# A change to a kernel

A Trainium2 kernel in raw Bass. Each change is traced through the code before it is run; then its result is given, and at the end why.

## The inputs

From the reference program:

~~~python
kernel_name = 'mk_gnn_preln_d2_gnn_r8_4a5d30'
~~~

The reference program's inputs, by name, type and shape:

~~~text
x: float32 [6250, 256]
src: int32 [106250]
dst: int32 [106250]
edge_attr_4: float32 [106250, 4]
edge_attr_8: float32 [106250, 8]
node_vec1: float32 [6250, 1]
L0_gnn_W_sc0: float32 [64, 64]
L0_gnn_W_sc1: float32 [64, 64]
L0_gnn_W_lin1_0: float32 [64, 64]
L0_gnn_W_lin1_1: float32 [64, 64]
L0_gnn_fc_w0: float32 [8, 64]
L0_gnn_fc_w1: float32 [64, 256]
L0_gnn_W_lin2_0: float32 [128, 64]
L0_gnn_W_lin2_1: float32 [128, 64]
L1_gnn_W0: float32 [256, 256]
L1_gnn_al0: float32 [4, 64]
L1_gnn_ar0: float32 [4, 64]
L1_gnn_b0: float32 [256]
L1_gnn_W1: float32 [256, 256]
L1_gnn_al1: float32 [4, 64]
L1_gnn_ar1: float32 [4, 64]
L1_gnn_b1: float32 [256]
~~~

## The kernel

This version passes the check below. Parts that the changes do not touch are left out, as marked.

~~~python
from contextlib import ExitStack
import concourse.bass as bass
from concourse import mybir
F32 = mybir.dt.float32
I32 = mybir.dt.int32
ACT = mybir.ActivationFunctionType
ALU = mybir.AluOpType
AX = mybir.AxisListType
P = 128
N = 6250
E = 106250
D = 256
MUL = 64
HEADS = 4
HF = D // HEADS
NBAS = 8
RN = 64
G = 8
GE = G * P
NG = -(-E // GE)
# ... lines 21 to 23 left out
NB = 4
TW = NW // NB
# ... lines 26 to 32 left out
VT = QV * VP
QT = VT // 4
REAL = NPB - 1
MIN_QUADS, MAX_QUADS = -(-NG // 4), -(-(NG + N // TW) // 4)
TR = G * HEADS
LANES = HEADS * (G + 1)
SCRATCH = 9476
ZW = D + 2 * HEADS
PLACES = NB * TW + G * TW + NW
# ... lines 42 to 51 left out
def allocate(nc, ctx, io):
# ... lines 53 to 55 left out
    def sb(name, shape, dt=F32):
        return ctx.enter_context(nc.sbuf_tensor(name, shape, dt))
# ... lines 58 to 63 left out
    m.z_rows = [dram(f"z_rows{l}", (NC, ZW)) for l in range(2)]
# ... lines 65 to 76 left out
    m.first = sb("first", [P, NG, NB + 1])
    m.pick_cols = sb("pick_cols", [P, 2 * NW])
    m.quarters = sb("quarters", [P, NB])
# ... lines 80 to 88 left out
    m.wz = [sb(f"wz{l}", [P, 2, ZW]) for l in range(2)]
# ... lines 90 to 109 left out
def load_rest(eng, m, last_quad):
    first = eng.value_load(m.tab[0:1, bass.ds(last_quad + (3 * VT + 1 + QT), 1)], min_val=0, max_val=REAL - 1)
    lead = eng.value_load(m.tab[0:1, bass.ds(last_quad + (3 * VT + 1 + 2 * QT), 1)], min_val=1, max_val=MAX_QUADS)
    return first, lead
# ... lines 114 to 126 left out
def front_stage(nc, m):
    io = m.io
    V = nc.vector
    with ExitStack() as ctx:
        def sem(name):
            return m.sems.enter_context(nc.semaphore("fr_" + name))
        def ps(name):
            return ctx.enter_context(nc.psum_tensor("fr_" + name, [P, 512], F32))
# ... lines 135 to 144 left out
        b.rows = [part(P, PAIRS) for _ in range(ROW_SLOTS)]
# ... lines 146 to 151 left out
        ends = part(1, 2 * NG, I32)
        first_i = part(1, NTILES, I32)
        last_i = part(1, NTILES, I32)
        first_f = part(1, NB * NG)
        spans = part(1, NB * NG)
# ... lines 157 to 182 left out
        ps_rows, ps_first = ps("rows"), ps("first")
# ... lines 184 to 188 left out
        (s_bn, s_mv, s_sd, s_rs, s_nm, s_rz, s_h, s_h_pool, s_pT, s_hT, s_pO, s_rows, s_skip) = [
            sem(n) for n in ("bn", "mv", "sd", "rs", "nm", "rz", "h", "h_pool", "pT", "hT", "pO", "rows", "skip")]
        (s_ends, s_edges, s_dstrows, s_lin1, s_nvec, s_w, s_zero, s_blank, s_ident, s_iota, s_lanes, s_heads, s_sel, s_dve, s_pairs,
         s_first, s_places, s_bc, s_tab, s_tabback, s_flags, s_attT, s_att_wT, s_att, s_att_out) = [
            sem(n) for n in ("ends", "edges", "dstrows", "lin1", "nvec", "weights", "zeroed", "blank", "ident", "iota", "lanes",
                             "heads", "sel", "dve", "pairs", "first", "places", "rows_broadcast", "table_stored", "table_loaded",
# ... lines 195 to 199 left out
        def _(sp):
# ... lines 201 to 207 left out
            def first_layer():
                sp.wait_ge(s_zero, 1)
                for c in range(2):
                    for half in range(2):
                        rows = slice(half * MUL, half * MUL + MUL)
                        at = half * MUL
                        scalar_part = c == 0 and half == 0
                        sp.dma_start(m.lin1[rows, c, at:at + MUL],
                                     io["W_lin1_0" if scalar_part else "W_lin1_1"]).then_inc(s_lin1, 16)
                        sp.dma_start(m.lin1[rows, c, 2 * MUL + at:2 * MUL + at + MUL],
# ... lines 218 to 272 left out
            def store(n):
                sp.wait_ge(s_rows, 2 * n + 2)
                r = n % ROW_SLOTS
                sp.dma_start(pairs_of(m.h_rows, n), b.rows[r]).then_inc(st_rows[r], 16)
# ... lines 277 to 282 left out
            sp.dma_start(ends, io["dst_ends"]).then_inc(s_ends, 16)
# ... lines 284 to 302 left out
        def _(pool):
# ... lines 304 to 312 left out
            def lanes():
                nc.gpsimd.iota(m.drop[:], [[-1, TW]], base=0, channel_multiplier=1, allow_small_or_imprecise_dtypes=True)
                nc.gpsimd.memset(m.perm[:], 0.0)
                nc.gpsimd.memset(m.lane_sel[:], 0.0)
                nc.gpsimd.memset(m.fac_mask[:], 0.0)
                nc.gpsimd.memset(m.headsel[:], 0.0).then_inc(s_lanes, 1)
                pool.wait_ge(s_lanes, 1)
                sel = m.headsel[:, :, :].rearrange("h c (a f) -> h (c a) f", a=2)
                nc.gpsimd.affine_select(out=sel, in_=sel, compare_op=ALU.not_equal, fill=1.0, base=0,
                                        pattern=[[-1, HEADS], [0, HF]], channel_multiplier=1)
                fwd, bwd = [m.perm[:, k * LANES:(k + 1) * LANES].rearrange("r (h e) -> r h e", h=HEADS) for k in range(2)]
                for entries, lane, tiles in ((fwd[:, :, 1:G + 1], 0, G), (fwd[:, :, 0], G, 0),
                                             (bwd[:, :, 0:G], 1, G), (bwd[:, :, G], G, 0)):
                    nc.gpsimd.affine_select(out=entries, in_=entries, compare_op=ALU.not_equal, fill=1.0, base=-lane,
                                            pattern=[[-(G + 1), HEADS]] + ([[-1, tiles]] if tiles else []),
                                            channel_multiplier=1)
                EACH = LANES // HEADS
                spread = m.lane_sel[:, 0:P].rearrange("r (a f) -> r a f", a=2)
                half = m.fac_mask[:, 0:2]
                nc.gpsimd.affine_select(out=spread, in_=spread, compare_op=ALU.not_equal, fill=1.0, base=0,
                                        pattern=[[-EACH, 2], [0, HF]], channel_multiplier=1)
                nc.gpsimd.affine_select(out=half, in_=half, compare_op=ALU.is_ge, fill=LOW, base=0,
                                        pattern=[[-2 * EACH, 2]], channel_multiplier=1).then_inc(s_lanes, 1)
                pool.wait_ge(s_lanes, 2)
                nc.gpsimd.affine_select(out=spread, in_=spread, compare_op=ALU.not_equal, fill=1.0, base=-2 * EACH,
                                        pattern=[[-EACH, 2], [0, HF]], channel_multiplier=1)
                nc.gpsimd.affine_select(out=half, in_=half, compare_op=ALU.is_ge, fill=LOW, base=2 * EACH - 1,
                                        pattern=[[2 * EACH, 2]], channel_multiplier=-1)
                nc.gpsimd.affine_select(out=m.lane_sel[:, P:], in_=m.lane_sel[:, P:], compare_op=ALU.not_equal,
                                        fill=1.0, base=0, pattern=[[-EACH, HEADS]], channel_multiplier=1).then_inc(s_lanes, 1)
# ... lines 343 to 377 left out
            for n in range(NPB + 0):
                if n < NPB:
                    hidden(n)
                if n == 1:
                    lanes()
# ... lines 383 to 389 left out
        def _(pe):
# ... lines 391 to 399 left out
            def first_places():
                pe.wait_ge(s_dve, FIRST_DONE)
                nc.tensor.matmul(ps_first[:, 0:NB * NG], ones_lhs, first_f, start=True, stop=True).then_inc(s_first, 1)
# ... lines 403 to 464 left out
        def _(dve):
# ... lines 466 to 489 left out
            def skip(n, t):
# ... lines 491 to 494 left out
                V.scalar_tensor_tensor(sk[:, t, 0:MUL], pO[n % 2][t][:, D:D + MUL], zc, sk[:, t, 0:MUL], ALU.mult, ALU.add)
                V.scalar_tensor_tensor(
                    sk[:, t, MUL:D].rearrange("p (v c) -> p v c", c=3),
                    pO[n % 2][t][:, D + MUL:2 * D].rearrange("p (c v) -> p v c", c=3), zc,
                    sk[:, t, MUL:D].rearrange("p (v c) -> p v c", c=3), ALU.mult, ALU.add).then_inc(s_skip, 1)
# ... lines 500 to 505 left out
            def step_counts():
                dve.wait_ge(s_ends, 48)
                done(V.tensor_copy(first_f, first_i[:, 0::2]))
                marks["first"] = count[0]
                done(V.tensor_tensor(spans, last_i[:, 1::2], first_i[:, 0::2], ALU.subtract))
                done(V.tensor_reduce(widest, spans.rearrange("o (g k) -> o g k", k=NB), AX.X, ALU.max))
                V.tensor_scalar(wide, widest, float(TW), None, ALU.is_ge)
                done(V.tensor_tensor(span, ends[:, NG:2 * NG], ends[:, 0:NG], ALU.subtract))
# ... lines 514 to 517 left out
                done(V.scalar_tensor_tensor(wins, wins, 1.0, span7, ALU.add, ALU.add))
                done(V.tensor_tensor_scan(incl, ones_row, wins, 0.0, ALU.mult, ALU.add))
                V.tensor_tensor(rows3[:, 0:NG], incl, wins, ALU.subtract)
                done(V.tensor_scalar(rows3[:, 2 * NG:3 * NG], wide, float(TW - NW), float(NW), ALU.mult, ALU.add))
                done(V.tensor_tensor(rows3[:, NG:2 * NG], rows3[:, 0:NG], rows3[:, 2 * NG:3 * NG], ALU.mult))
                done(V.tensor_tensor(rows3[:, NG:2 * NG], ends[:, 0:NG], rows3[:, NG:2 * NG], ALU.subtract))
                marks["rows"] = count[0]
                done(V.tensor_copy(total[:, 0:1], incl[:, NG - 1:NG]))
                done(V.tensor_scalar(total[:, 0:1], total[:, 0:1], 3.0, None, ALU.add))
                done(V.tensor_scalar(total[:, 1:2], total[:, 0:1], -4.0, None, ALU.add))
                V.tensor_scalar(m.nsteps[:, :], total, 2, None, ALU.arith_shift_right)
            def lane_places():
                dve.wait_ge(s_lanes, 2)
                done(V.tensor_reduce(m.lane_low[:], m.perm[:, 0:LANES:G + 1], AX.X, ALU.add))
                V.tensor_scalar(m.lane_low[:], m.lane_low[:], -LOW, LOW, ALU.mult, ALU.add)
            def node_places():
# ... lines 534 to 537 left out
                V.tensor_scalar(m.quarters[:], m.cols[:, 0:NB], quarter[:, 1:2], None, ALU.is_equal)
# ... lines 539 to 541 left out
            def table():
# ... lines 543 to 551 left out
                done(V.tensor_reduce(cnt, h, AX.X, ALU.add))
                done(V.tensor_scalar(group, cnt, -1.0, None, ALU.add))
# ... lines 554 to 558 left out
                done(V.tensor_reduce(both, h2, AX.X, ALU.add))
                done(V.tensor_tensor(at, vcol, width, ALU.mult))
                done(V.tensor_tensor(at, at, base, ALU.add))
# ... lines 562 to 589 left out
            def block_places():
                dve.wait_ge(s_tabback, 64)
                block_of, first, lead = [m.tab[:, 3 * VT + 1 + k * QT:3 * VT + 1 + (k + 1) * QT] for k in range(3)]
# ... lines 593 to 597 left out
                done(V.tensor_tensor_scan(done_by[:, 1:QT + 1], quad_ones, final, 0.0, ALU.add, ALU.min))
                V.tensor_copy(first, done_by[:, 1:QT + 1])
                V.scalar_tensor_tensor(lead, gcols[0:1, 0:QT], 1.0, done_by[:, 1:QT + 1], ALU.add, ALU.subtract)
                done(V.tensor_tensor(final, done_by[:, 1:QT + 1], done_by[:, 0:QT], ALU.subtract))
                done(V.scalar_tensor_tensor(final, done_by[:, 1:QT + 1], -float(NPB), final, ALU.add, ALU.mult))
                done(V.tensor_scalar(block_of, final, float(REAL), None, ALU.add))
# ... lines 604 to 633 left out
            assert (marks["first"], marks["rows"], marks["table"], marks["flags"]) == (
                FIRST_DONE, ROWS_DONE, TABLE_DONE, FLAGS_DONE), marks
        @block.scalar
        def _(act):
# ... lines 638 to 655 left out
            def rows(n, t):
# ... lines 657 to 661 left out
                nc.scalar.activation(tile(b.rows[r])[:, t, :], pO[n % 2][t][:, 0:D], ACT.Copy, scale=zs).then_inc(s_rows, 1)
            def edge_places():
                act.wait_ge(s_first, 1)
                nc.scalar.copy(m.first[:, :, 0:NB], ps_first[:, 0:NB * NG].rearrange("p (g j) -> p g j", j=NB))
                for j in range(NB):
                    at = slice(j * TW, (j + 1) * TW)
                    ins = nc.scalar.copy(m.first[at, :, NB], ps_first[at, j:NB * NG:NB])
# ... lines 669 to 674 left out
            def att_weights(l):
                act.wait_ge(s_att, l + 1)
                at = 2 * l * 2 * HEADS
                nc.scalar.copy(m.wz[l][:, :, D:ZW],
                               ps_rows[:, at:at + 4 * HEADS].rearrange("p (c j) -> p c j", c=2)).then_inc(s_att_out, 1)
            for n in range(NPB + 3):
# ... lines 681 to 685 left out
                if n >= 3:
                    rows(n - 3, 0)
                    rows(n - 3, 1)
# ... lines 689 to 704 left out
STAGED = G + NB + 1
# ... lines 706 to 709 left out
def stage_places(nc, act, m, v, g, staged, columns, staged_ready):
    first = load_columns(act, m, v)
    minus_base = m.minus_base[:, bass.ds(v, 1)]
    nc.scalar.activation(staged[:, 0:G], m.dst[:, bass.ds(g * G, G)], ACT.Identity, bias=minus_base)
    nc.scalar.activation(staged[:, G:STAGED], m.first[:, bass.ds(g, 1), :].rearrange("p o k -> p (o k)"), ACT.Relu,
                         bias=minus_base)
    nc.scalar.copy(columns, m.pick_cols[:, bass.ds(first, NW)]).then_inc(staged_ready, 1)
def places_of(rec):
    a, b = NB * TW, NB * TW + G * TW
# ... lines 719 to 721 left out
def one_hot(hot, k):
    at = ((k % 2) * NB + k // 2) * TW
    return hot[:, at:at + TW]
def conv_stage(nc, m):
    V = nc.vector
    UNIT = 4
    BLOCKS = 8
    with ExitStack() as ctx:
        def sem(name):
            return m.sems.enter_context(nc.semaphore("ce_" + name))
# ... lines 732 to 760 left out
        node.rows = part(2 * ZW, slots=1)[0]
# ... lines 762 to 765 left out
        ps_part = ctx.enter_context(nc.psum_tensor("ce_part", [P, BLOCKS * MUL], F32))
# ... lines 767 to 771 left out
        second.x, second.hT, second.rows = xg[0][:, 0:2 * D], xg[1][:, 0:2 * PB], xg[2][:, 0:2 * ZW]
# ... lines 773 to 779 left out
        x_in, y_in, s_pX, s_x1, s_bn, s_mv, s_sd, s_rs, s_nm, s_h, s_pT, s_hT, s_pZ, s_rows, st_x1, st_hT, st_rows, dve_go = [
            sem("node_" + n) for n in ("x_in", "y", "pX", "x1", "bn", "mv", "sd", "rs", "nm", "h", "pT", "hT", "pZ", "rows",
# ... lines 782 to 791 left out
        def _(sp):
# ... lines 793 to 812 left out
            def store_rows(n, k, b=node):
                sp.wait_ge(s_rows, k * 2 + 4)
                sp.dma_start(rows_of(m.z_rows[0], n), tile(b.rows, ZW)).then_inc(st_rows, 16)
# ... lines 816 to 838 left out
            first, lead = load_rest(sp, m, last_quad)
# ... lines 840 to 842 left out
            with sp.Fori(first, REAL, 2) as n:
# ... lines 844 to 852 left out
        def _(act):
# ... lines 854 to 878 left out
            def rows(k, t):
# ... lines 880 to 882 left out
                nc.scalar.copy(node.rows[:, t * ZW:(t + 1) * ZW], ps_node[:, 0:ZW]).then_inc(s_rows, 1)
            def last_rows(k, t, b):
# ... lines 885 to 887 left out
                nc.scalar.copy(b.rows[:, t * ZW:(t + 1) * ZW], b.tables[t][:, 0:ZW]).then_inc(s_rows, 1)
            def step(quad, r, ahead):
# ... lines 890 to 895 left out
                nc.scalar.copy(sums, ps_part[:, :]).then_inc(sums_ready, 1)
# ... lines 897 to 900 left out
                if r == 3:
                    rows(quad, 1)
                if ahead >= 4:
                    stage(v + 4, r)
                if r == 2:
                    rows(quad, 0)
# ... lines 907 to 910 left out
            first, lead = load_rest(act, m, last_quad)
            with act.Fori(first, REAL, 2) as n:
# ... lines 913 to 939 left out
        def _(pe):
# ... lines 941 to 944 left out
            def weights(v, u, q):
# ... lines 946 to 948 left out
                for a in range(2):
                    for half in range(2):
                        rows = slice(half * RN, half * RN + RN)
                        col = (2 * a + q) * P
                        ins = nc.tensor.matmul(ps_w[q][:, 2 * half + a, :, :].rearrange("p k f -> p (k f)"),
                                               hidT[u][rows, col:col + P], m.fc1[rows, :], start=True, stop=True)
                ins.then_inc(w_ready, 1)
            def tile_sums(v, u, q):
# ... lines 957 to 960 left out
                for c in range(4):
                    for j in range(NB):
                        blocks = msg[q][:, j * BLOCKS * MUL:(j + 1) * BLOCKS * MUL].rearrange("p (b f) -> p b f", b=BLOCKS)
                        out = ps_part[j * TW:(j + 1) * TW, :].rearrange("p (b f) -> p b f", b=BLOCKS)
                        at = ((q * NB + j) * 4 + c) * TW
# ... lines 966 to 999 left out
            def table(k, t):
# ... lines 1001 to 1003 left out
                for c in range(2):
                    ins = nc.tensor.matmul(ps_node[:, 0:ZW], node.hT[:, c * PB + t * P:c * PB + (t + 1) * P],
                                           m.wz[0][:, c, :], start=(c == 0), stop=(c == 1))
                ins.then_inc(s_pZ, 1)
            def last_table(k, t, b):
                pe.wait_ge(s_hT, k + 1)
                for c in range(2):
                    ins = nc.tensor.matmul(b.tables[t][:, 0:ZW], b.hT[:, c * PB + t * P:c * PB + (t + 1) * P],
# ... lines 1012 to 1040 left out
            first, lead = load_rest(pe, m, last_quad)
            with pe.Fori(first, REAL, 2) as n:
# ... lines 1043 to 1052 left out
        def _(dve):
# ... lines 1054 to 1067 left out
            def one_hots(v, r, stored):
# ... lines 1069 to 1072 left out
                tiles = staged[r][:, 0:G].rearrange("p (j t) -> p j t", j=NB)
                beyond = staged[r][:, G:G + NB].rearrange("p (j o) -> p j o", o=1)
                V.tensor_tensor(rel.rearrange("p (q j) -> p j q", j=NB), tiles, beyond.broadcast_to([P, NB, 2]), ALU.subtract
                                ).then_inc(rel_ready, 1)
                V.tensor_tensor(selT[u].rearrange("p (j n) -> p j n", j=NB),
                                m.drop[:, :].rearrange("p (o n) -> p o n", o=1).broadcast_to([P, NB, TW]),
                                beyond.broadcast_to([P, NB, TW]), ALU.is_equal)
# ... lines 1080 to 1084 left out
            def node_picks(v, r):
                V.tensor_scalar(pick[r % 2], columns[r], staged[r][:, G + NB:STAGED], None, ALU.is_equal).then_inc(pick_ready, 1)
# ... lines 1087 to 1097 left out
            def add_window(v):
# ... lines 1099 to 1102 left out
                V.tensor_tensor(cols, cols, ps_sum[:, :, :], ALU.add).then_inc(added, 1)
# ... lines 1104 to 1113 left out
            def state(n, k, loaded, b=node):
# ... lines 1115 to 1117 left out
                for t in range(2):
                    zc = m.nvec[:, bass.ds(n * 2 + t, 1)]
                    V.scalar_tensor_tensor(x[:, t, 0:MUL], b.ps[:, t * D:t * D + MUL], zc, x[:, t, 0:MUL],
                                           ALU.mult, ALU.add)
                    ins = V.scalar_tensor_tensor(
                        x[:, t, MUL:D].rearrange("p (v c) -> p v c", c=3),
                        b.ps[:, t * D + MUL:(t + 1) * D].rearrange("p (c v) -> p v c", c=3), zc,
                        x[:, t, MUL:D].rearrange("p (v c) -> p v c", c=3), ALU.mult, ALU.add)
# ... lines 1126 to 1163 left out
            dve.sem_inc(s_pT, 1)
            dve.sem_inc(msg_ready, UNIT)
            V.memset(ps_sum[:], 0.0).then_inc(added, 1)
            one_hots(0, 0, None)
            node_picks(0, 0)
            scaled_one_hots(0, 0)
            all_steps(dve, last_quad, step)
            add_window(last_quad * 4 + 3)
            first, lead = load_rest(dve, m, last_quad)
            with dve.Fori(first, REAL, 2) as n:
                k = n + lead
                take_sums(n, k, last_quad * 4 + 6)
                take_sums(n + 1, k + 1, last_quad * 4 + 6, second)
                clear_sums(n, k)
                clear_sums(n + 1, k + 1)
                state(n, k, k * 16 + 32)
                state(n + 1, k + 1, k * 16 + 32, second)
                scales(k)
                scales(k + 1, second)
def gat_stage(nc, m, layer):
    V = nc.vector
    with ExitStack() as ctx:
        def sem(name):
            return m.sems.enter_context(nc.semaphore(f"ge{layer}_" + name))
        def sb(name, shape, dt=F32):
            return ctx.enter_context(nc.sbuf_tensor(f"ge{layer}_" + name, shape, dt))
        def ps(name, shape):
            return ctx.enter_context(nc.psum_tensor(f"ge{layer}_" + name, shape, F32))
        free, free_scratch = [3 * NC], [0]
        def part(width, parts=P):
            a = m.nodes[0:parts, free[0]:free[0] + width]
            free[0] += width
            assert free[0] <= 5 * NC
            return a
        def scratch(width, parts=P):
            a = m.scratch[0:parts, free_scratch[0]:free_scratch[0] + width]
            free_scratch[0] += width
            assert free_scratch[0] <= SCRATCH
            return a
        zg = [part(G * ZW) for r in range(4)]
        rec = [scratch(PLACES) for r in range(4)]
        selT, hot, pick = [list(a) for a in zip(*[places_of(a) for a in rec])]
        hotT = scratch(2 * P)
        idx = [scratch(G).bitcast(I32) for r in range(4)]
        erw = [scratch(HEADS) for r in range(4)]
        er4 = scratch(NB * HEADS)
        sums = scratch(D + HEADS)
        seg = [scratch(P + 1, LANES) for u in range(2)]
        run = [scratch(2 * LANES, 1) for u in range(2)]
        state = scratch(2 * LANES, 1)
        ends = scratch(2 * P, LANES)
        start_at = scratch(1, LANES)
        top = scratch(P, LANES)
        raw = scratch(TR)
        score = [scratch(LANES) for u in range(2)]
        diff = [scratch(LANES) for u in range(2)]
        node = Mem()
        node.x, node.h, node.hT, node.skip = [part(2 * PB) for _ in range(4)]
        node.rows = part(2 * ZW)
        node.den = part(PB, HEADS)
        node.zero = part(1)
        fd = [sb(f"fd{u}", [LANES, 1]) for u in range(2)]
        fac = [sb(f"fac{u}", [LANES, 3]) for u in range(2)]
        ps_eT = ps("eT", [LANES, 512])
        ps_hotT = ps("hotT", [P, 512])
        ps_er = ps("er", [P, 512])
        ps_node = ps("node", [P, 512])
        ps_runs = ps("runs", [P, 512])
        ps_part = ps("part", [P, 512])
        ps_sum = [ps(f"sum{u}", [P, 512]) for u in range(2)]
        second = Mem()
        second.x, second.h, second.hT, second.skip = [zg[0][:, i * 2 * PB:(i + 1) * 2 * PB] for i in range(4)]
        second.rows = zg[1][:, 0:2 * ZW]
        second.den = zg[1][0:HEADS, 2 * ZW:2 * ZW + PB]
        node.ps, second.ps = ps_node, ps_er
        node.tables, second.tables = [ps_node, ps_hotT], [ps_er, ps_runs]
        FAC = 3 * NW
        eT = ps_eT[:, 0:P]
        lv = ps_runs[0:1, 0:2 * LANES]
# ... lines 1243 to 1248 stand in the diff
        ROWS = 2 if layer == 0 else 1
        er_in = [sem(f"er_in{r}") for r in range(4)]
        rec_in = [sem(f"places_in{r}") for r in range(4)]
        seg_in = [sem(f"seg_in{u}") for u in range(2)]
        got = [sem(f"gathered{r}") for r in range(4)]
        (sp_done, pe_go, idx_ready, pool_go, hotT_ps, hotT_ready, er4_ps, er4_ready,
         er_ready, raw_ready, score_ready, eT_ready, ends_ready, lv_ready, state_ready, ini_ready, init_ready, fwd_ready,
         max_ready, maxT_ready, diff_ready, ex_ready, rows_scaled, rows_act_ready, half_summed, part_summed, sums_ready, scaled,
         summed, added) = [
            sem(n) for n in ("sp_done", "pe_go", "idx_ready", "pool_go", "hotT_ps", "hotT_ready", "er4_ps", "er4_ready", "er_ready", "raw_ready", "score_ready",
                             "eT_ready", "ends_ready", "lv_ready", "state_ready", "ini_ready", "init_ready", "fwd_ready",
                             "max_ready", "maxT_ready", "diff_ready", "ex_ready", "rows_scaled", "rows_act_ready",
                             "half_summed", "part_summed", "sums_ready", "scaled", "summed", "added")]
        block = ctx.enter_context(nc.Block())
        def lanes(a):
            return a.rearrange("p (h e) -> p e h", h=HEADS)[:, 0:G, :]
        def numerators(r):
            return zg[r].rearrange("p (k w) -> p k w", w=ZW)[:, :, D:D + HEADS]
        def head_rows(r, k, h):
            at = k * ZW + h * HF
            return zg[r][:, at:at + HF]
        @block.sync
        def _(sp):
            last_quad = load_last_quad(sp, m)
            def load_er(v, r):
                base = load_base(sp, m, v)
                sp.dma_start(erw[r], m.z_rows[layer][bass.ds(base, NW), D + HEADS:ZW]).then_inc(er_in[r], 16)
            def load_places(v, r):
                sp.dma_start(rec[r], places_row(m, v)).then_inc(rec_in[r], 16)
            def load_seg(v, u):
                g = load_group(sp, m, v)
                sp.dma_start(seg[u], m.tile_flags[bass.ds(g * LANES, LANES), :]).then_inc(seg_in[u], 16)
                sp.dma_start(run[u], m.run_flags[bass.ds(g, 1), :]).then_inc(seg_in[u], 16)
            def load_x(n, k):
                sp.wait_ge(s_hT, k + 1)
                sp.dma_start(node.x, m.hT[layer][bass.ds(n, 1), :, :].rearrange("o p n -> (o p) n")).then_inc(x_in, 16)
            def load_skip(n, k):
                sp.wait_ge(s_rows, k + 1)
                sp.dma_start(tile(node.skip), rows_of(m.x1_rows, n)).then_inc(skip_in, 16)
            def load_second(n, k):
                sp.wait_ge(s_den, k)
                sp.dma_start(second.x, m.hT[layer][bass.ds(n, 1), :, :].rearrange("o p n -> (o p) n")).then_inc(x_in, 16)
                if layer == 1:
                    sp.dma_start(tile(second.skip), rows_of(m.x1_rows, n)).then_inc(skip_in, 16)
            def store_hT(n, k, b=node):
                sp.wait_ge(s_hT, k + 2)
                sp.dma_start(m.hT[1][bass.ds(n, 1), :, :].rearrange("o p n -> (o p) n"), b.hT).then_inc(st_hT, 16)
            def store_rows(n, k, b=node):
                sp.wait_ge(s_rows, k * ROWS + 2 * ROWS)
                if layer == 0:
                    sp.dma_start(rows_of(m.z_rows[1], n), tile(b.rows, ZW)).then_inc(st_rows, 16)
                else:
                    sp.dma_start(rows_of(m.io["out"], n), tile(b.rows)).then_inc(st_rows, 16)
            for r in range(3):
                load_places(r, r)
            for r in range(4):
                load_er(r, r)
            for u in range(2):
                load_seg(u, u)
            slot = Mem()
            def step(quad, r, ahead):
                v = quad * 4 + r
                if r == 0:
                    slot.n = load_block(sp, m, quad)
                    load_x(slot.n, quad)
                    if layer == 1:
                        load_skip(slot.n, quad)
                if ahead >= 3:
                    sp.wait_ge(summed, v + 1)
                    load_places(v + 3, (r + 3) % 4)
                if ahead >= 4:
                    sp.wait_ge(er4_ps, v + 1)
                    load_er(v + 4, r)
                if ahead >= 2:
                    sp.wait_ge(diff_ready, v + 1)
                    load_seg(v + 2, r % 2)
                if r == 2 and layer == 0:
                    store_hT(slot.n, quad)
                if r == 3:
                    store_rows(slot.n, quad)
            sp.sem_inc(s_hT, 1)
            sp.sem_inc(s_rows, ROWS)
            sp.sem_inc(st_hT, 16)
            sp.sem_inc(st_rows, 16)
            all_steps(sp, last_quad, step)
            first, lead = load_rest(sp, m, last_quad)
            for r in range(4):
                sp.wait_ge(er_in[r], last_quad * 16 + 16)
                sp.wait_ge(rec_in[r], last_quad * 16 + 16).then_inc(sp_done, 1)
            for u in range(2):
                sp.wait_ge(seg_in[u], last_quad * 64 + 64).then_inc(sp_done, 1)
            with sp.Fori(first, REAL, 2) as n:
                k = n + lead
                load_x(n, k)
                if layer == 1:
                    load_skip(n, k)
                load_second(n + 1, k + 1)
                for part_of in (store_hT, store_rows) if layer == 0 else (store_rows,):
                    part_of(n, k)
                    part_of(n + 1, k + 1, second)
                for st in (st_hT, st_rows) if layer == 0 else (st_rows,):
                    sp.wait_ge(st, k * 16 + 48).then_inc(sp_done, 1)
        @block.scalar
        def _(act):
            last_quad = load_last_quad(act, m)
            def copy_hotT(v):
                act.wait_ge(hotT_ps, v + 1)
                nc.scalar.copy(hotT, ps_hotT[:, 0:2 * P]).then_inc(hotT_ready, 1)
            def exponential(k, b=node):
                act.wait_ge(s_v, k + 1)
                nc.scalar.activation(b.h, b.x, ACT.Relu, scale=-1.0).then_inc(s_neg, 1)
                act.wait_ge(s_neg, k + 1)
                nc.scalar.activation(b.h, b.h, ACT.Exp, scale=-1.0).then_inc(s_ex, 1)
                act.wait_ge(s_ex, k + 1)
                nc.scalar.activation(b.ps[:, :], b.h, ACT.Copy, bias=-1.0).then_inc(s_em, 1)
            def rows(k, t):
                act.wait_ge(s_pZ, k * 2 + (t + 1))
                if t == 0:
                    act.wait_ge(st_rows, k * 16 + 16)
                nc.scalar.copy(node.rows[:, t * ZW:(t + 1) * ZW], ps_node[:, 0:ZW]).then_inc(s_rows, 1)
            def last_rows(k, t, b):
                act.wait_ge(s_pZ, k * 2 + (t + 1))
                if t == 0 and b is node:
                    act.wait_ge(st_rows, k * 16 + 16)
                nc.scalar.copy(b.rows[:, t * ZW:(t + 1) * ZW], b.tables[t][:, 0:ZW]).then_inc(s_rows, 1)
            for r in range(4):
                stage_sources(nc, act, m, r, idx[r], idx_ready)
            for v in range(2):
# ... lines 1377 to 1382 stand in the diff
            def step(quad, r, ahead):
                v = quad * 4 + r
                u = r % 2
                if ahead >= 2:
                    copy_hotT(v + 2)
                if ahead >= 4:
                    stage_sources(nc, act, m, v + 4, idx[r], idx_ready)
                act.wait_ge(ex_ready, v * 2 + 2)
                for k in range(1, G, 2):
                    for h in range(HEADS):
                        at = k * ZW + D + h
                        ins = nc.scalar.activation(head_rows(r, k, h), head_rows(r, k, h), ACT.Copy,
                                                   scale=zg[r][:, at:at + 1])
                ins.then_inc(rows_act_ready, 1)
                act.wait_ge(part_summed, v + 5)
                act.wait_ge(summed, v + 1)
                nc.scalar.copy(sums, ps_part[:, 0:D + HEADS]).then_inc(sums_ready, 1)
                if ahead >= 1:
                    exponentials(v + 1, (r + 1) % 4, 1 - u)
                if r == 1:
                    exponential(quad)
                if r >= 2 and layer == 0:
                    rows(quad, r - 2)
            all_steps(act, last_quad, step)
            first, lead = load_rest(act, m, last_quad)
            with act.Fori(first, REAL, 2) as n:
                k = n + lead
                exponential(k)
                exponential(k + 1, second)
                if layer == 0:
                    for t in range(2):
                        last_rows(k, t, node)
                    for t in range(2):
                        last_rows(k + 1, t, second)
        @block.gpsimd
        def _(pool):
            last_quad = load_last_quad(pool, m)
            def step(quad, r, ahead):
                v = quad * 4 + r
                pool.wait_ge(idx_ready, v + 1).then_inc(pool_go, 1)
                for q, released in ((0, half_summed), (1, part_summed)):
                    pool.wait_ge(released, v + 1).then_inc(pool_go, 1)
                    for k in range(q, G, 2):
                        nc.gpsimd.indirect_dma_start(
                            zg[r][:, k * ZW:(k + 1) * ZW], None, m.z_rows[layer],
                            bass.IndirectOffsetOnAxis(ap=idx[r][:, k:k + 1], axis=0)).then_inc(got[r], 16)
            pool.sem_inc(half_summed, 4)
            all_steps(pool, last_quad, step)
        @block.tensor
        def _(pe):
            last_quad = load_last_quad(pe, m)
            def transpose_hot(v, r):
                pe.wait_ge(er4_ready, v + 1).then_inc(pe_go, 1)
                for q in range(2):
                    ins = nc.tensor.transpose(ps_hotT[:, q * P:(q + 1) * P], hot[r][:, q * P:(q + 1) * P], m.ident[:])
                ins.then_inc(hotT_ps, 1)
            def block_er(v, r, loaded):
                pe.wait_ge(rec_in[r], loaded)
                pe.wait_ge(hotT_ready, v + 1)
                pe.wait_ge(er_in[r], loaded)
                nc.tensor.matmul(ps_er4, selT[r], erw[r], start=True, stop=True).then_inc(er4_ps, 1)
            def spread_er(v):
                pe.wait_ge(hotT_ready, v + 2)
                W = NB * HEADS
                for q in range(2):
                    ins = nc.tensor.matmul(ps_er[:, q * W:(q + 1) * W], hotT[:, q * P:(q + 1) * P], er4,
                                           start=(q == 0), stop=True, skip_group_check=True)
                ins.then_inc(er_ready, 1)
            def transpose_scores(v, u):
                pe.wait_ge(score_ready, v + 1).then_inc(pe_go, 1)
                nc.tensor.transpose(eT, score[u], m.ident[:]).then_inc(eT_ready, 1)
            def line_up(v):
                pe.wait_ge(ends_ready, v + 1).then_inc(pe_go, 1)
                for k in range(2):
                    at = slice(k * LANES, (k + 1) * LANES)
                    ins = nc.tensor.matmul(lv[:, at], ends[:, P - 1 + k:P + k], m.perm[:, at],
                                           start=(k == 0), stop=True, skip_group_check=True)
                ins.then_inc(lv_ready, 1)
            def hand_back(v):
# ... lines 1462 to 1466 left out
            def transpose_max(v):
                pe.wait_ge(max_ready, v + 1).then_inc(pe_go, 1)
                nc.tensor.transpose(ps_max, top, m.ident[0:LANES, 0:LANES]).then_inc(maxT_ready, 1)
# ... lines 1470 to 1476 left out
            def tile_sums(v, r, q):
                if q == 0:
                    pe.wait_ge(rows_scaled, v + 1)
# ... lines 1480 to 1482 left out
                for j in range(NB):
                    k = 2 * j + q
                    ins = nc.tensor.matmul(ps_part[j * TW:(j + 1) * TW, 0:D + HEADS], one_hot(hot[r], k),
                                           zg[r][:, k * ZW:k * ZW + D + HEADS], start=(q == 0), stop=(q == 1),
# ... lines 1487 to 1504 left out
            def table(k, t):
# ... lines 1506 to 1508 left out
                for c in range(2):
                    ins = nc.tensor.matmul(ps_node[:, 0:ZW], node.hT[:, c * PB + t * P:c * PB + (t + 1) * P],
                                           m.wz[1][:, c, :], start=(c == 0), stop=(c == 1))
                ins.then_inc(s_pZ, 1)
            def last_table(k, t, b):
                pe.wait_ge(s_hT, k + 2)
                for c in range(2):
                    ins = nc.tensor.matmul(b.tables[t][:, 0:ZW], b.hT[:, c * PB + t * P:c * PB + (t + 1) * P],
# ... lines 1517 to 1536 left out
            transpose_max(0)
            spread_er(1)
            block_er(2, 2, 16)
            transpose_hot(2, 2)
            transpose_scores(1, 1)
            def step(quad, r, ahead):
                v = quad * 4 + r
                u = r % 2
                if ahead >= 1:
                    line_up(v + 1)
                tile_sums(v, r, 0).then_inc(half_summed, 1)
                if ahead >= 1:
                    hand_back(v + 1)
                if ahead >= 2:
                    spread_er(v + 2)
                if ahead >= 3:
                    block_er(v + 3, (r + 3) % 4, quad * 16 + (16 if r == 0 else 32))
                tile_sums(v, r, 1).then_inc(part_summed, 1)
                if ahead >= 1:
                    transpose_max(v + 1)
                if r == 0:
                    spread(quad)
                if r >= 2 and layer == 0:
                    table(quad, r - 2)
                if r == 2 and layer == 1:
                    to_rows(quad)
                if ahead >= 3:
                    transpose_hot(v + 3, (r + 3) % 4)
                if ahead >= 2:
                    transpose_scores(v + 2, u)
                factors(v, u)
                window_sums(v, r)
            all_steps(pe, last_quad, step)
            first, lead = load_rest(pe, m, last_quad)
            with pe.Fori(first, REAL, 2) as n:
                k = n + lead
                spread(k)
                spread(k + 1, second)
                if layer == 0:
                    for t in range(2):
                        last_table(k, t, node)
                    for t in range(2):
                        last_table(k + 1, t, second)
                else:
                    to_rows(k)
                    to_rows(k + 1, second)
        @block.vector
        def _(dve):
            last_quad = load_last_quad(dve, m)
            cols = m.nodes[:, 0:2 * NC].rearrange("p (c n) -> p c n", c=2)
            den = m.nodes[0:HEADS, 2 * NC:3 * NC]
            def place_er(v):
                dve.wait_ge(er4_ps, v + 1)
                V.tensor_tensor(er4.rearrange("p (j h) -> p j h", j=NB),
                                m.quarters[:, :].rearrange("p (j o) -> p j o", o=1).broadcast_to([P, NB, HEADS]),
                                ps_er4.rearrange("p (o h) -> p o h", o=1).broadcast_to([P, NB, HEADS]),
                                ALU.mult).then_inc(er4_ready, 1)
            def scores(v, r, gathered):
                dve.wait_ge(er_ready, v + 1)
                dve.wait_ge(got[r], gathered)
                el = zg[r].rearrange("p (a q w) -> p q a w", q=2, w=ZW)[:, :, :, D:D + HEADS]
                er = ps_er[:, 0:TR].rearrange("p (q a h) -> p q a h", q=2, h=HEADS)
                both = raw.rearrange("p (a q h) -> p q a h", q=2, h=HEADS)
                V.tensor_tensor(both, el, er, ALU.add).then_inc(raw_ready, 1)
                dve.wait_ge(raw_ready, v + 1)
                by_tile = raw.rearrange("p (k h) -> p k h", k=G)
                V.scalar_tensor_tensor(lanes(score[r % 2]), by_tile, NEG_SLOPE, by_tile, ALU.mult, ALU.max
                                       ).then_inc(score_ready, 1)
            def within_tiles(v, u, loaded):
                dve.wait_ge(eT_ready, v + 1)
                dve.wait_ge(seg_in[u], loaded)
                V.tensor_tensor_scan(ends[:, 0:P], seg[u][:, 0:P], eT, start_at, ALU.add, ALU.max)
                V.tensor_tensor_scan(ends[:, 2 * P - 1:P - 1:-1], seg[u][:, P:0:-1], eT[:, ::-1], LOW, ALU.add, ALU.max
                                     ).then_inc(ends_ready, 1)
            def over_tiles(v, u):
                dve.wait_ge(lv_ready, v + 1)
                V.tensor_tensor_scan(state[:, 0:LANES], run[u][:, 0:LANES], lv[:, 0:LANES], LOW, ALU.add, ALU.max)
                V.tensor_tensor_scan(state[:, 2 * LANES - 1:LANES - 1:-1], run[u][:, 2 * LANES - 1:LANES - 1:-1],
                                     lv[:, 2 * LANES - 1:LANES - 1:-1], LOW, ALU.add, ALU.max).then_inc(state_ready, 1)
            def into_tiles(v, u):
# ... lines 1617 to 1627 stand in the diff
                                       ALU.add, ALU.subtract)
            def differences(v, u):
# ... lines 1630 to 1638 stand in the diff
                scale_rows(r, 0, NB)
                scale_rows(r, NB, G).then_inc(rows_scaled, 1)
            def scale_first(v, u, base):
                dve.wait_ge(summed, v + 2)
                dve.wait_ge(added, v + 2)
                first = cols[:, :, bass.ds(base, 1)]
                V.tensor_tensor(first, first, ps_sum[u][:, FAC:FAC + 2].rearrange("p (c o) -> p c o", o=1), ALU.mult)
                V.tensor_tensor(den[:, bass.ds(base, 1)], den[:, bass.ds(base, 1)], ps_sum[u][0:HEADS, FAC + 2:FAC + 3],
                                ALU.mult).then_inc(scaled, 1)
            def add_window(v, u, base):
                dve.wait_ge(scaled, v + 2)
                window = cols[:, :, bass.ds(base, NW)]
                V.tensor_tensor(window, window, ps_sum[u][:, 0:2 * NW].rearrange("p (c n) -> p c n", c=2), ALU.add)
                dwin = den[:, bass.ds(base, NW)]
                V.tensor_tensor(dwin, dwin, ps_sum[u][0:HEADS, 2 * NW:3 * NW], ALU.add).then_inc(added, 1)
            def denominators(n, k, windows, b=node):
                if b is node:
                    dve.wait_ge(added, windows)
                    dve.wait_ge(s_pR, k + 1)
                V.tensor_scalar(b.den, den[:, bass.ds(n * PB, PB)], 1e-30, None, ALU.max).then_inc(s_max, 1)
                dve.wait_ge(s_max, k + 1)
                V.reciprocal(b.den, b.den).then_inc(s_den, 1)
            def node_state(n, k, loaded, b=node):
                x, t = chunks(b.x), chunks(b.ps[:, :])
                dve.wait_ge(x_in, loaded)
                dve.wait_ge(s_pR, k + 2)
                V.tensor_tensor(t, cols[:, :, bass.ds(n * PB, PB)], t, ALU.mult).then_inc(s_t, 1)
                dve.wait_ge(s_t, k + 1)
                for c in range(2):
                    ins = V.scalar_tensor_tensor(x[:, c, :], x[:, c, :], m.bias[layer][:, c:c + 1], t[:, c, :],
                                                 ALU.add, ALU.add)
                ins.then_inc(s_v, 1)
            def clear_sums(n):
                every = chunks(m.nodes[:, 0:3 * NC], 3)
                V.tensor_copy(every[:, :, bass.ds(n * PB, PB)],
                              node.zero.rearrange("p (c o) -> p c o", c=1).broadcast_to([P, 3, PB]))
            def elu(k, b=node):
                dve.wait_ge(s_em, k + 1)
                if layer == 0 and b is node:
                    dve.wait_ge(st_hT, k * 16 + 16)
                V.scalar_tensor_tensor(b.hT, b.x, 0.0, b.ps[:, :], ALU.max, ALU.add).then_inc(s_hT, 1)
            def output(k, loaded, b=node):
                dve.wait_ge(s_pT, k + 1)
                dve.wait_ge(skip_in, loaded)
                if b is node:
                    dve.wait_ge(st_rows, k * 16 + 16)
                V.tensor_tensor(b.rows[:, 0:2 * D], b.ps[:, :], b.skip, ALU.add).then_inc(s_rows, 1)
            V.memset(node.zero, 0.0)
            dve.sem_inc(s_pR, 1)
            V.memset(ps_sum[1][:], 0.0).then_inc(added, 1)
            V.memset(start_at, LOW)
            for u in range(2):
                V.memset(score[u], LOW)
                V.memset(diff[u], 0.0)
            dve.sem_inc(summed, 1)
            place_er(0)
            scores(0, 0, 16 * G)
            place_er(1)
            within_tiles(0, 0, 32)
            over_tiles(0, 0)
            into_tiles(0, 0)
            finish_tiles(0, 0)
            differences(0, 0)
            scores(1, 1, 16 * G)
            place_er(2)
            scale_even_rows(0, 0)
            within_tiles(1, 1, 32)
            slot = Mem()
            def step(quad, r, ahead):
                v = quad * 4 + r
                u = r % 2
                if r == 0:
                    slot.n = load_block(dve, m, quad)
                if r == 0:
                    slot.base = load_base(dve, m, v - 1)
                base = slot.base
                if ahead >= 1:
                    over_tiles(v + 1, 1 - u)
                scale_first(v - 1, 1 - u, base)
                add_window(v - 1, 1 - u, base)
                if r == 0:
                    denominators(slot.n, quad, quad * 4 + 2)
                if r == 2:
                    elu(quad)
# ... lines 1723 to 1744 left out
            last = last_quad * 4 + 3
            base = load_base(dve, m, last)
            scale_first(last, 1, base)
            add_window(last, 1, base)
            first, lead = load_rest(dve, m, last_quad)
            with dve.Fori(first, REAL, 2) as n:
# ... lines 1751 to 1774 left out
def kernel(**inputs):
# ... lines 1776 to 1779 left out
    def padded(rows, n, fill=0):
        out = np.full((n,) + rows.shape[1:], fill, rows.dtype)
        out[:rows.shape[0]] = rows
# ... lines 1783 to 1810 left out
~~~

## The check

Each version is built for the chip and then run in the instruction-level simulator with its race detector on. The run must end, and the outputs must be finite and agree with the reference within bounds. A version can fail by a data race, a semaphore race, a deadlock, NaN or inf, wrong values, a read of memory that it has not written, or a refusal by the build. The simulator fills memory that was never written with NaN and refuses most reads of bytes that still belong to an earlier tile. The race detector takes semaphore waits and drains, with what follows from them, as order. Queue order serves between TensorE's matmuls and transposes, except in the row-tile case below; on another engine it does not order a compute instruction's write after an earlier compute instruction's read, whatever the distance. It also counts as data races, when nothing orders them, two engines on one PSUM bank and 32-partition quadrant, reads included; two matmuls from different row tiles of one tiling mode into one bank and quadrant; and two Pool instructions in which different Q7 cores both read or both write the same 16 partitions, the cores being counted from each operand's start partition. A wait on an engine's compute instruction covers its earlier compute instructions. Most reads of SBUF or PSUM bytes last written under another tensor's name are refused, padding included.

## Change 1, to the kernel above

~~~diff
--- before.py
+++ after.py
@@ -1243,6 +1243,8 @@
         ini = ps_runs[0:LANES, 128:130]
         ps_max = ps_runs[:, 256:256 + LANES]
         ps_er4 = ps_hotT[:, 2 * P:2 * P + HEADS]
+        ps_ex = ps_part[:, 512 - TR:512]
+        ahead_max = ps_eT[:, P:2 * P]
         (x_in, skip_in, s_max, s_den, s_pR, s_t, s_v, s_neg, s_ex, s_em, s_hT, s_pT, s_pZ, s_rows, st_hT, st_rows) = [
             sem("node_" + n) for n in ("x_in", "skip_in", "max", "den", "pR", "t", "v", "neg", "ex", "em", "hT", "pT", "pZ",
                                        "rows", "st_hT", "st_rows")]
@@ -1377,6 +1379,7 @@
                 copy_hotT(v)
             def exponentials(v, r, u):
                 act.wait_ge(diff_ready, v + 1)
+                nc.scalar.activation(ps_ex.rearrange("p (k h) -> p k h", k=G), lanes(diff[u]), ACT.Exp)
                 nc.scalar.activation(numerators(r), lanes(diff[u]), ACT.Exp).then_inc(ex_ready, 1)
                 nc.scalar.activation(fac[u][:, :], m.fac_mask[:, :], ACT.Exp, bias=fd[u][:, 0:1]).then_inc(ex_ready, 1)
             exponentials(0, 0, 0)
@@ -1617,11 +1620,11 @@
                 dve.wait_ge(ini_ready, v + 1)
                 V.tensor_copy(ends[:, P - 1:P + 1], ini).then_inc(init_ready, 1)
                 dve.wait_ge(init_ready, v + 1)
-                V.tensor_tensor_scan(top, seg[u][:, 0:P], eT, ends[:, P - 1:P], ALU.add, ALU.max).then_inc(fwd_ready, 1)
+                V.tensor_tensor_scan(ahead_max, seg[u][:, 0:P], eT, ends[:, P - 1:P], ALU.add, ALU.max).then_inc(fwd_ready, 1)
                 V.tensor_tensor(start_at, ends[:, P - 1:P], m.lane_low[:], ALU.add)
             def finish_tiles(v, u):
                 dve.wait_ge(fwd_ready, v + 1)
-                V.tensor_tensor_scan(top[:, ::-1], seg[u][:, P:0:-1], top[:, ::-1], ends[:, P:P + 1], ALU.add, ALU.max
+                V.tensor_tensor_scan(top[:, ::-1], seg[u][:, P:0:-1], ahead_max[:, ::-1], ends[:, P:P + 1], ALU.add, ALU.max
                                      ).then_inc(max_ready, 1)
                 dve.wait_ge(max_ready, v + 1)
                 V.scalar_tensor_tensor(fd[u][:, :], ends[:, P - 1:P], seg[u][:, 0:1], top[:, 0:1],
@@ -1630,9 +1633,8 @@
                 dve.wait_ge(maxT_ready, v + 1)
                 V.tensor_tensor(lanes(diff[u]), lanes(score[u]), lanes(ps_max), ALU.subtract).then_inc(diff_ready, 1)
             def scale_rows(r, first, last):
-                by_tile = zg[r].rearrange("p (k w) -> p k w", w=ZW)[:, first:last:2]
-                rows = by_tile[:, :, 0:D].rearrange("p k (h f) -> p k h f", h=HEADS)
-                by = by_tile[:, :, D:D + HEADS].rearrange("p k (h o) -> p k h o", o=1)
+                rows = zg[r].rearrange("p (k w) -> p k w", w=ZW)[:, first:last:2, 0:D].rearrange("p k (h f) -> p k h f", h=HEADS)
+                by = ps_ex.rearrange("p (k h o) -> p k h o", k=G, o=1)[:, first:last:2]
                 return V.tensor_tensor(rows, rows, by.broadcast_to([P, len(range(first, last, 2)), HEADS, HF]), ALU.mult)
             def scale_even_rows(v, r):
                 dve.wait_ge(ex_ready, v * 2 + 1)
~~~

### Trace

1. Hunks in order.
 - Names: `ps_ex` is columns 480:512 of `ps_part` (TR = 8·4 = 32). `ahead_max` is columns 128:256 of `ps_eT`, on 36 partitions.
 - ACT `exponentials`: one added Exp from `lanes(diff[u])` into `ps_ex`, without an increment.
 - DVE `into_tiles`: the forward scan writes `ahead_max` instead of `top`; `finish_tiles` reads `ahead_max` and writes `top`.
 - DVE `scale_rows`: the factor comes from `ps_ex` instead of the numerator columns of `zg[r]`.

2. Operand legality. The forward scan takes `seg[u]` (SBUF) and `eT` (PSUM), with its initial value in SBUF. The backward scan takes `seg[u]` and `ahead_max`. The multiply takes `rows` (SBUF) and `by` (PSUM). The PSUM page of the Trainium skill allows one PSUM tensor input per VectorE instruction, and each of these has one. All PSUM writes are F32, and no Pool instruction touches them.

3. Shapes. `ps_ex` as (k h o) with k=8, o=1 gives h=4. The slice 0:4:2 has tiles 0,2; 4:8:2 has 4,6. Both give [P,2,4,1], broadcast to [P,2,4,64], matching `rows`. `lanes(diff[u])` is [P,8,4], so the added Exp fills all 32 columns in (k h) order. The values equal those put in `numerators(r)`.

4. Does DVE read `ps_ex` before it is written? `scale_even_rows` waits `ex_ready` at 2v+1. For v=0 that is 1, which needs the first incrementing activation; a wait on it covers the added Exp in front. The bytes carry the name of `ps_part` in this stage, so nothing older is read.

5. Can PE write the `ps_part` bank while ACT writes `ps_ex`? `exponentials(0)` precedes any sums, since `tile_sums(0, r, 0)` needs `rows_scaled` at 1, after DVE's scaling. In step v=0, ACT waits `part_summed` at 5, copies `sums`, then runs `exponentials(1)`. The count has an offset of four whose PE or other increment is in left-out lines; the copy of `sums` rests on the same count. PE's next access is `tile_sums(1,1,0)`, behind `pe.wait_ge(rows_scaled, v + 1)` = 2. That follows the DVE scaling, which follows `ex_ready` at 3. A middle trip v=9 reads the same: ACT writes for 10 after `part_summed` 14, and PE waits `rows_scaled` 11. On the last trip `ahead >= 1` is false and nothing is written.

6. Can DVE's read of `ps_ex` meet ACT or PE in that bank? For v=1 the DVE read lies between `ex_ready` 3 and `rows_scaled` 2. ACT's copy of `sums` for 0 came earlier in ACT's queue and is covered by that `ex_ready`. ACT's next access is the copy for 1, after `part_summed` 6, whose matmuls waited for `rows_scaled` 2. During the DVE read ACT scales odd rows in SBUF only. The rewrite of `ps_ex` for 2 sits behind the same `part_summed`, so write after read and write after write are both closed by semaphores.

7. PE's `start` on columns 0:260 clears accumulation bits over the bank, not data; in any case `ps_ex` is already consumed. ACT's write sets no bits, and the sums use different columns.

8. Does PE's next transpose into `ps_eT` meet the now later DVE use of that bank? Formerly the last use was the forward scan; now it is the backward scan, which increments `max_ready`. PE's prologue runs `transpose_max(0)` before `transpose_scores(1, 1)`, and the former waits `max_ready` 1. In step v, `transpose_max(v + 1)` waits v+2 and stands before `transpose_scores(v + 2, u)`. For v=0: `max_ready` 2, then eT of 2; for v=9: `max_ready` 11, then eT of 11. The DVE use is finished on every trip. The printed DVE start also places `scores(1, 1)` after `finish_tiles(0, 0)`. The step's DVE lines are left out, but PE's own wait suffices.

9. Inside DVE: `finish_tiles` waits `fwd_ready` before reading all 128 columns of `ahead_max`, and waits `max_ready` afterwards, so the next forward scan's write follows that read. The ranges 0:128 and 128:256 do not overlap. `top` is now first written in `finish_tiles`, after the point where its old write was ordered against PE's transpose and the `fd` read. The forward result lands at the same indices and both operands are reversed alike.

10. `diff[u]` gains an ACT reader in front of the numerators' activation, so any wait on `ex_ready` covers it. No wait or increment was added or dropped, so counts and deadlock state stand. The `factors` lines are left out; the printed consumers put their result in `ps_sum`. The tail's node buffers use `ps_node`, `ps_er`, `ps_hotT` and `ps_runs`, not the two changed banks.

11. No fault is found. The riskiest new access is the backward scan's read from the `ps_eT` bank, closed by `pe.wait_ge(max_ready, v + 1)` ahead of the next score transpose. Next is `ps_ex`, closed by `rows_scaled` and `part_summed`. The forecast is a pass, with the left-out DVE and `factors` lines as residual doubt.

Verdict before the run: it passes the check (chance of passing: 88 in 100).

### Result

The version passed the check. It also gave the right result on a Trainium2 chip.

## Why change 1 passed

A near version failed with a data race:

~~~text
PsumBankConflict: PSUM bank conflict (core 0): Activation WRITE(ge0_er) and the earlier PE WRITE(ge0_er) both use PSUM bank 2, partitions 0-31, and nothing orders them: the earlier instruction is PE instruction #5374 and engine Activation is only synchronized with PE instructions through #5372.
Prior Instruction I-6322 :  PE Matmult out=[dt.float32@ge0_er_set+16:[[512, 128], [1, 16]]] in=[dt.float32@scratch_set+2352:[[9476, 128], [1, 16]], dt.float32@scratch_set+2176:[[9476, 128], [1, 128]]] start_tensor_calc=False stop_tensor_calc=True tile_size=(128, 128) tile_position=(0, 0)  update:S[ge0_er_ready]++1
[cut]
~~~

From that version to this one:

~~~diff
--- before.py
+++ after.py
@@ -1244,5 +1244,5 @@
         ps_max = ps_runs[:, 256:256 + LANES]
         ps_er4 = ps_hotT[:, 2 * P:2 * P + HEADS]
-        ps_ex = [ps_er[:, (2 + u) * TR:(3 + u) * TR] for u in range(2)]
+        ps_ex = ps_part[:, 512 - TR:512]
         ahead_max = ps_eT[:, P:2 * P]
         (x_in, skip_in, s_max, s_den, s_pR, s_t, s_v, s_neg, s_ex, s_em, s_hT, s_pT, s_pZ, s_rows, st_hT, st_rows) = [
@@ -1380,5 +1380,5 @@
             def exponentials(v, r, u):
                 act.wait_ge(diff_ready, v + 1)
-                nc.scalar.activation(ps_ex[u].rearrange("p (k h) -> p k h", k=G), lanes(diff[u]), ACT.Exp)
+                nc.scalar.activation(ps_ex.rearrange("p (k h) -> p k h", k=G), lanes(diff[u]), ACT.Exp)
                 nc.scalar.activation(numerators(r), lanes(diff[u]), ACT.Exp).then_inc(ex_ready, 1)
                 nc.scalar.activation(fac[u][:, :], m.fac_mask[:, :], ACT.Exp, bias=fd[u][:, 0:1]).then_inc(ex_ready, 1)
@@ -1633,12 +1633,12 @@
                 dve.wait_ge(maxT_ready, v + 1)
                 V.tensor_tensor(lanes(diff[u]), lanes(score[u]), lanes(ps_max), ALU.subtract).then_inc(diff_ready, 1)
-            def scale_rows(r, u, first, last):
+            def scale_rows(r, first, last):
                 rows = zg[r].rearrange("p (k w) -> p k w", w=ZW)[:, first:last:2, 0:D].rearrange("p k (h f) -> p k h f", h=HEADS)
-                by = ps_ex[u].rearrange("p (k h o) -> p k h o", k=G, o=1)[:, first:last:2]
+                by = ps_ex.rearrange("p (k h o) -> p k h o", k=G, o=1)[:, first:last:2]
                 return V.tensor_tensor(rows, rows, by.broadcast_to([P, len(range(first, last, 2)), HEADS, HF]), ALU.mult)
             def scale_even_rows(v, r):
                 dve.wait_ge(ex_ready, v * 2 + 1)
-                scale_rows(r, r % 2, 0, NB)
-                scale_rows(r, r % 2, NB, G).then_inc(rows_scaled, 1)
+                scale_rows(r, 0, NB)
+                scale_rows(r, NB, G).then_inc(rows_scaled, 1)
             def scale_first(v, u, base):
                 dve.wait_ge(summed, v + 2)
~~~

The easiest place to break was the bank that receives the extra Exp. In the near version it was `ps_er`. The message's matmul writes 16 columns from column 16 and updates `er_ready`, so it is the second matmul of `spread_er`. The pair is likely the prologue's. PE runs `transpose_max(0)` and then `spread_er(1)`, while `exponentials(0, 0, 0)` waits only for `diff_ready`, which reaches back through `maxT_ready` to `transpose_max(0)`. That fits the message's order through #5372 against a write at #5374.

With `ps_ex = ps_part[:, 512 - TR:512]` the prologue has no such partner. The first `tile_sums` stands behind `pe.wait_ge(rows_scaled, v + 1)`, which follows DVE's read of the first Exp. Later, ACT passes `act.wait_ge(part_summed, v + 5)` and copies `sums` before it writes the next Exp. PE re-enters only after DVE has scaled the rows. The columns are disjoint too: sums use 0 to 259, the Exp 480 to 511.

`ahead_max` is kept safe by `pe.wait_ge(max_ready, v + 1)` in `transpose_max`, which PE issues before the next score transpose.

The deciding rule is engine separation per PSUM bank and 32-partition quadrant. The message reports it, and the Trainium skill's PSUM page states it.

The trace in hindsight. The forecast was right. Steps 5 and 6 decided it, with step 8 for the `ps_eT` bank. One clause of step 6 is too narrow: during the DVE read ACT may also run `copy_hotT(v + 2)`, which reads `ps_hotT` in PSUM. That is another bank, so the conclusion stands. The counts hold on a recount: `part_summed` 5 then `rows_scaled` 2, and 14 then 11 at the middle trip. Step 5 rested partly on the left-out increments behind the offset of four in `part_summed`. Steps 8 and 10 rested partly on the left-out DVE step and `factors` lines. The pass settles those doubts for the cases run in the simulator, and the chip gave the right result as well. The trace never asked why the prologue is the weak place for other banks, but its prologue check in step 5 closes this one.

To carry over. When an engine's scratch result moves into a PSUM bank that TensorE also writes, check the prologue separately from the loop: find the wait that orders each PE write in that bank against the new write and its reader, even where the columns are disjoint.
